# A change to a kernel

A Trainium2 kernel in raw Bass for eight cores. Each change is traced through the code before it is run; then its result is given, and at the end why.

## The inputs

From the reference program:

~~~python
kernel_name = 'mk_macaron_d1_jaxref_1024_24bc87'
def setup_inputs(seed: int = 0):
    np.random.seed(seed)
    _w = jnp.asarray
    def _L0_attn_setup():
        import jax, jax.numpy as jnp
        import numpy as np
        NUM_LANDMARKS = 64
        key = jax.random.key(seed)
        ks = jax.random.split(key, 4)
        B, S, D = (4, 4096, 1024)
        init = 0.02
        return {'hidden_states': jax.random.normal(ks[0], (B, S, D), dtype=jnp.float32), 'Wq': jax.random.normal(ks[1], (D, D), dtype=jnp.float32) * init, 'bq': jnp.zeros((D,), dtype=jnp.float32), 'Wk': jax.random.normal(ks[2], (D, D), dtype=jnp.float32) * init, 'bk': jnp.zeros((D,), dtype=jnp.float32), 'Wv': jax.random.normal(ks[3], (D, D), dtype=jnp.float32) * init, 'bv': jnp.zeros((D,), dtype=jnp.float32)}
    _L0_attn_in = _L0_attn_setup()
    def _L0_ffn_setup():
        import jax, jax.numpy as jnp
        import numpy as np
        B, S, D = (4, 512, 1024)
        E, K, H = (64, 8, 256)
        ES, HS = (2, 2048)
        key = jax.random.key(seed)
        ks = jax.random.split(key, 8)
        scale = 0.02
        rn = lambda k, shape, s: jax.random.normal(k, shape, jnp.float32) * s
        return {'x': rn(ks[0], (B, S, D), 1.0), 'router_w': rn(ks[1], (D, E), scale), 'router_b': jnp.zeros((E,), jnp.float32), 'w1': rn(ks[2], (E, D, H), scale), 'b1': jnp.zeros((E, H), jnp.float32), 'w2': rn(ks[3], (E, H, D), scale), 'b2': jnp.zeros((E, D), jnp.float32), 'sw1': rn(ks[4], (ES, D, HS), scale), 'sb1': jnp.zeros((ES, HS), jnp.float32), 'sw2': rn(ks[5], (ES, HS, D), scale), 'sb2': jnp.zeros((ES, D), jnp.float32)}
    _L0_ffn_in = _L0_ffn_setup()
    _d = {
        "L0_attn_hidden_states": _L0_attn_in["hidden_states"],
        "L0_attn_Wq": _L0_attn_in["Wq"],
        "L0_attn_bq": _L0_attn_in["bq"],
        "L0_attn_Wk": _L0_attn_in["Wk"],
        "L0_attn_bk": _L0_attn_in["bk"],
        "L0_attn_Wv": _L0_attn_in["Wv"],
        "L0_attn_bv": _L0_attn_in["bv"],
        "L0_ffn_router_w": _L0_ffn_in["router_w"],
        "L0_ffn_router_b": _L0_ffn_in["router_b"],
        "L0_ffn_w1": _L0_ffn_in["w1"],
        "L0_ffn_b1": _L0_ffn_in["b1"],
        "L0_ffn_w2": _L0_ffn_in["w2"],
        "L0_ffn_b2": _L0_ffn_in["b2"],
        "L0_ffn_sw1": _L0_ffn_in["sw1"],
        "L0_ffn_sb1": _L0_ffn_in["sb1"],
        "L0_ffn_sw2": _L0_ffn_in["sw2"],
        "L0_ffn_sb2": _L0_ffn_in["sb2"],
    }
    _x0 = _d["L0_attn_hidden_states"]
    _d["L0_attn_hidden_states"] = jax.random.normal(jax.random.fold_in(jax.random.key(seed), 1), (8, 2048, 1024), dtype=_x0.dtype)
    del _x0
    return _d
~~~

## The kernel

This version passes the check below. Parts that the changes do not touch are left out, as marked.

~~~python
import numpy as np
import ml_dtypes
import contextlib
import concourse.bass as bass
import concourse.mybir as mybir
from concourse.bass_utils import run_bass_kernel_spmd
F32 = mybir.dt.float32
BF16 = mybir.dt.bfloat16
F16 = mybir.dt.float16
I32 = mybir.dt.int32
U32 = mybir.dt.uint32
AF = mybir.ActivationFunctionType
ALU = mybir.AluOpType
AX = mybir.AxisListType
B, S, D = 8, 2048, 1024
E, TOPK, H = 64, 8, 256
ES, HS = 2, 2048
L = 64
EPS = 1e-5
NST = 3
NT = S // 128
NDK = D // 128
NTL = S * TOPK // 128 + E - 1
NTP = NTL + 1
TILE_OF = [s // NST + (s % NST) * (NTP // NST) for s in range(NTP)]
SKIP = 100000.0
WSO, XGO, XTO, HTO, MO, CWTO = 0, 8192, 14336, 18432, 19456, 21504
SWO, HO, YO, SMO, UBO, ARENA = 25600, 66560, 74752, 87040, 91136, 97280
RTO = 10240
NSW = 4
NCG = 10
CASTS_AFTER = {5: 2, 7: 6, 9: 2, 11: 6, 13: 2, 15: 5}
C_I192, C_I64, C_KV, C_TOKV, C_IOP, C_AP4, C_F32 = 0, 192, 256, 272, 288, 289, 293
C_ID, C_LTRI, C_ONE, C_128, C_SU, C_TU, C_BF = 0, 128, 256, 384, 512, 576, 640
C_IDH, C_I128H, C_I192H, C_ONEH, C_SEL, C_F16 = 0, 128, 256, 448, 576, 960
def sw_place():
    slot, fill, seen = [], [], [0] * NSW
    for gb in range(32):
        s = gb % NSW if gb < 16 else (gb + 2) % NSW
        seen[s] += 1
        slot.append(s)
        fill.append(seen[s])
    return slot, fill
def shared_units(f, c):
    out = []
    for tc in range(4):
        out += [("S1", f, c, tc, hb) for hb in range(8)]
        out += [("S2", f, c, tc, ts, dc) for ts in range(4) for dc in range(2)]
    return out
def frees(u):
    f, c, tc = u[1:4]
    if tc != 3:
        return []
    if u[0] == "S1":
        return [c * 4 + u[4] // 4] if u[4] % 4 == 3 else []
    return [c * 4 + 2, c * 4 + 3] if u[4:] == (3, 1) else []
def make_plan():
    plan = []
    casts = [("CAST", i) for i in range(32)]
    def unit(u):
        plan.append(u)
        for b in frees(u):
            gb = u[1] * 16 + b + NSW
            if gb < 16 * (u[1] + 1):
                plan.append(("SW", gb))
                for _ in range(CASTS_AFTER.get(gb, 0)):
                    plan.append(casts.pop(0))
    def route(f):
        return ([("CNT", f), ("END", f), ("VPOS", f), ("WSEL", f)]
                + [("FIND", f, k) for k in range(TOPK)]
                + [("SLOT", f), ("CWT", f, 0), ("CWT", f, 1)]
                + [("INV", f, t) for t in range(NT)] + [("TIDX", f)])
    def ffn(f):
        ln = 2 * f
        for g in range(4):
            plan.append(("LNS", ln, g))
            plan.extend(("LNA", ln, t) for t in range(4 * g, 4 * g + 4))
            plan.append(("LOG", f, g))
            us = shared_units(f, 0)[16 * g:16 * g + 16]
            for u in us[:8]:
                unit(u)
            plan.append(("TOP", f, g))
            for u in us[8:]:
                unit(u)
        rest = shared_units(f, 1) + shared_units(f, 2)
        per = 2 if f == 0 else 1
        for it in route(f):
            plan.append(it)
            for u in rest[:per]:
                unit(u)
            rest = rest[per:]
        if f == 0:
            for u in rest + shared_units(f, 3):
                unit(u)
            rest = []
        assert not casts
        plan.extend(("UG", f, j) for j in range(3))
        plan.extend(("WG", f, j) for j in range(NST))
        for j in range(2):
            plan.append(("T", f, j))
            plan.append(("UG", f, j + 3))
        n, done = len(rest), 0
        for s in range(NTL):
            plan.append(("M1", f, s))
            if s + 2 < NTL:
                plan.append(("T", f, s + 2))
                if s + 5 < NTL:
                    plan.append(("UG", f, s + 5))
            while done < n * (2 * s + 1) // (2 * NTL):
                unit(rest[done])
                done += 1
            plan.append(("M2", f, s))
            if s + NST < NTL:
                plan.append(("WG", f, s + NST))
            while done < n * (2 * s + 2) // (2 * NTL):
                unit(rest[done])
                done += 1
            if f == 0 and s == NTL // 2:
                plan.append(("WK",))
                plan.append(("WV",))
        last = shared_units(f, 3) if f == 1 else []
        plan.extend(("CG", f, n) for n in range(NCG))
        for u in last[:16]:
            unit(u)
        for g in range(4):
            for u in last[16 * g + 16:16 * g + 32]:
                unit(u)
            for n in range(32 * g, 32 * g + 32):
                plan.append(("COMB", f, n))
                if n + NCG < 128:
                    plan.append(("CG", f, n + NCG))
            if f == 0:
                plan.append(("LNS", 1, g))
                plan.extend(("LNA", 1, t) for t in range(4 * g, 4 * g + 4))
    def attention():
        for t in range(NT + 1):
            if t < NT:
                plan.append(("K", t))
            if t >= 1:
                plan.append(("KL", t - 1))
        plan.append(("WQ",))
        plan.append(("KLE",))
        for t in range(NT + 2):
            if t < NT:
                plan.append(("V", t))
                plan.append(("KT", t))
            if 0 <= t - 1 < NT:
                plan.append(("K2", t - 1))
            if t >= 2:
                plan.append(("MID", t - 2))
        plan.append(("MIDE",))
        plan.extend(("SW", gb) for gb in range(16, 18))
        for t in range(NT + 3):
            if t < NT:
                plan.append(("Q", t))
            if 0 <= t - 1 < NT:
                plan.append(("QT", t - 1))
            if 0 <= t - 2 < NT:
                plan.append(("K1", t - 2))
            if t >= 3:
                plan.append(("O", t - 3))
        plan.extend(("SW", gb) for gb in range(18, 20))
    plan.append(("LOAD",))
    plan.extend(("SW", gb) for gb in range(NSW))
    plan.append(("XIN",))
    plan.extend(casts[:9])
    del casts[:9]
    ffn(0)
    attention()
    ffn(1)
    return plan
def build_nc():
    nc = bass.Bass("TRN2", target_bir_lowering=False)
    stack = contextlib.ExitStack()
    def din(name, shape, dt=F32):
        return nc.dram_tensor(name, list(shape), dt, kind="ExternalInput").ap()
    x_in = din("x", (S, D))
    wqkv = [din(n, (128, NDK * D)) for n in ("wq", "wk", "wv")]
    bqkv_in = din("bqkv", (3, D))
    wr_in = din("wr", (128, NDK * E))
    rb_in = din("rb", (1, E))
    w1_in = din("w1", (E * 128, NDK * H))
    w2_in = din("w2", (E * 128, 2 * D))
    b1_in = din("b1", (E, H))
    b2x_in = din("b2x", (E + ES, D))
    sw_in = din("sw", (16, 128, 4096))
    sb1_in = din("sb1", (128, 32))
    cf32_in = din("cf32", (128, C_F32))
    cbf_in = din("cbf", (128, C_BF), BF16)
    cf16_in = din("cf16", (128, C_F16), F16)
    x_out = nc.dram_tensor("out", [S, D], F32, kind="ExternalOutput").ap()
    wbf = nc.dram_tensor("wbf", [E * 128, NDK * H + 2 * D], BF16, kind="Internal").ap()
    u_dram = nc.dram_tensor("u_dram", [S, D], BF16, kind="Internal").ap()
    y_dram = nc.dram_tensor("y_dram", [NTL * 128, D], F32, kind="Internal").ap()
    def sb(name, shape, dt):
        return stack.enter_context(nc.sbuf_tensor(name, list(shape), dt))
    x_sb = sb("x_sb", (128, NT * D), F32)
    uT = sb("uT", (128, NDK * S), BF16)
    arena = sb("arena", (128, ARENA // 2), BF16)
    cf32 = sb("cf32_sb", (128, C_F32), F32)
    cbf = sb("cbf_sb", (128, C_BF), BF16)
    cf16 = sb("cf16_sb", (128, C_F16), F16)
    wr = sb("wr_sb", (128, NDK * E), BF16)
    rb = sb("rb_sb", (1, E), F16)
    b1 = sb("b1_sb", (E, H), F32)
    b2x = sb("b2x_sb", (E + ES, D), F16)
    sb1 = sb("sb1_sb", (128, 32), F32)
    bqkv = sb("bqkv_sb", (3, D), F16)
    tidx = sb("tidx", (128, NTP), I32)
    widx = sb("widx", (128, NTP), I32)
    b1sel = sb("b1sel", (128, 2 * NTP), F32)
    sidx = sb("sidx", (128, NT * TOPK), I32)
    wts = sb("wts", (128, NT * TOPK), F32)
    st = sb("st", (128, 48), F32)
    mv = sb("mv", (128, 2 * NT), F32)
    rstd = sb("rstd", (128, NT), F32)
    sd = sb("sd", (128, NT), F32)
    nm = sb("nm", (128, NT), F32)
    sme = sb("sme", (128, NT), F32)
    rk = sb("rk", (128, NT), F32)
    rq = sb("rq", (128, NT), F32)
    rc = sb("rc", (128, NT), F32)
    cnt = sb("cnt", (64, 4), F32)
    ge = sb("ge", (64, 16), F32)
    tileb = sb("tileb", (64, 1), BF16)
    tl128 = sb("tl128", (64, 128), BF16)
    def view(off, nbytes, dt=BF16):
        v = arena[:, off // 2:(off + nbytes) // 2]
        return v if dt == BF16 else v.bitcast(dt)
    ws = [view(WSO, 8192), view(SMO, 8192), view(SWO + 32768, 8192)]
    xg = [view(XGO + 2048 * i, 2048) for i in range(3)]
    xgT = [view(XTO + 2048 * i, 2048) for i in range(2)]
    hT = [view(HTO + 512 * i, 512) for i in range(2)]
    M = view(MO, 2048)
    cwT = view(CWTO, 4096, F16)
    swt = [view(SWO + 8192 * i, 8192) for i in range(NSW)]
    hsh = view(HO, 8192)
    yt = [view(YO + 4096 * i, 4096, F32) for i in range(3)]
    ub = [view(UBO + 2048 * i, 2048) for i in range(3)]
    ybk = [view(o + 4096 * i, 4096, F32) for o, n in ((0, 4), (YO, 4), (SWO + 32768, 2)) for i in range(n)]
    ex, exm, oh = (view(YO + 4096 * i, 4096, F32) for i in range(3))
    cwd = view(YO + 8192, 2048, F16)
    slotf, ixf, m8, hif, lof = (view(SMO + 512 * i, 512, F32) for i in range(5))
    ix8 = view(SMO + 512 * 5, 512, U32)
    hii, loi = view(SMO + 512 * 6, 512, I32), view(SMO + 512 * 7, 512, I32)
    ind = view(RTO, 384)
    ind2, oneh, wrow, same = (view(RTO + 384 + 768 * i, 768, F32) for i in range(4))
    Bm = [view(640 * i, 256, F16) for i in range(16)]
    Am = [view(640 * i + 256, 384, F16) for i in range(16)]
    wk_t, wv_t = view(SWO, 16384), view(SWO + 16384, 16384)
    kn = ([view(SWO + 32768 + 2048 * i, 2048, F16) for i in range(4)]
          + [view(HO + 2048 * i, 2048, F16) for i in range(4)]
          + [view(YO + 2048 * i, 2048, F16) for i in range(8)])
    ktq = [view(2048 * i, 2048, F16) for i in range(2)]
    k3 = [view(4096 + 2048 * i, 2048, F16) for i in range(2)]
    qn = [view(XGO + 2048 * i, 2048, F16) for i in range(3)]
    klT = view(XTO, 1024, F16)
    midb = view(XTO + 2048, 2048, F16)
    k1s = [view(HTO + 256 * i, 256, F16) for i in range(2)]
    k2s = [view(HTO + 512 + 128 * i, 128, F16) for i in range(2)]
    apr = [view(MO + 8 * i, 8, F16) for i in range(2)]
    p01 = stack.enter_context(nc.psum_tensor("p01", [128, 1024], F32))
    p23 = stack.enter_context(nc.psum_tensor("p23", [128, 1024], F32))
    p45 = stack.enter_context(nc.psum_tensor("p45", [128, 1024], F32))
    p6 = stack.enter_context(nc.psum_tensor("p6", [128, 512], F32))
    p7 = stack.enter_context(nc.psum_tensor("p7", [128, 512], F32))
    def sem(name):
        return stack.enter_context(nc.semaphore(name))
    d_x = [sem(f"d_x{g}") for g in range(4)]
    d_cst, d_cw = sem("d_cst"), sem("d_cw")
    d_sw = [sem(f"d_sw{i}") for i in range(NSW)]
    d_cast, d_u = sem("d_cast"), [sem(f"d_u{i}") for i in range(3)]
    d_xg = [sem(f"d_xg{i}") for i in range(3)]
    d_w = [sem(f"d_w{i}") for i in range(NST)]
    d_y = [sem(f"d_y{i}") for i in range(3)]
    d_cg = [sem(f"d_cg{k}") for k in range(NCG)]
    d_wk, d_wv, d_wq, d_out = sem("d_wk"), sem("d_wv"), sem("d_wq"), sem("d_out")
    dve_ms = sem("dve_ms")
    pe_tr, act_tr = sem("pe_tr"), sem("act_tr")
    pe_log, pe_cnt, pe_end, pe_v, pe_w, pe_inv = (sem(f"pe_{n}") for n in ("log", "cnt", "end", "v", "w", "inv"))
    pe_s1, pe_s2, pe_m1, pe_m2 = (sem(f"pe_{n}") for n in ("s1", "s2", "m1", "m2"))
    pe_l, pe_kl, pe_k2, pe_mid, pe_k1, pe_o = (sem(f"pe_{n}") for n in ("l", "kl", "k2", "mid", "k1", "o"))
    act_sd, dve_var = sem("act_sd"), sem("dve_var")
    act_e, act_s1, act_h, act_ex = (sem(f"act_{n}") for n in ("e", "s1", "h", "ex"))
    act_kl, act_k2, act_mid, act_k1 = (sem(f"act_{n}") for n in ("kl", "k2", "mid", "k1"))
    v_ = sem("dve_self")
    dve_u, dve_nm, dve_top, dve_cnt, dve_ind, dve_w = (sem(f"dve_{n}") for n in ("u", "nm", "top", "cnt", "ind", "w"))
    dve_cwd, dve_inv, dve_tidx, dve_y, dve_s2 = (sem(f"dve_{n}") for n in ("cwd", "inv", "tidx", "y", "s2"))
    dve_cb, dve_mx, dve_r, dve_k3, dve_o = (sem(f"dve_{n}") for n in ("cb", "mx", "r", "k3", "o"))
    plan = make_plan()
    tr = {}
    for it in plan:
        if it[0] in ("LNA", "T", "KT", "QT", "CWT", "WSEL"):
            tr[it] = len(tr) + 1
    sw_slot, sw_fill = sw_place()
    among = set()
    for f in range(2):
        a, b = plan.index(("M1", f, 0)), plan.index(("M2", f, NTL - 1))
        among |= {it for it in plan[a:b] if it[0] == "S2"}
    s2_before = [sum(1 for it in plan[:plan.index(("M1", f, 0))] if it[0] == "S2") for f in range(2)]
    def bank_s2(it):
        return p45[:, 0:512] if it in among else p45[:, (n2(*it[1:]) % 2) * 512:(n2(*it[1:]) % 2) * 512 + 512]
    def n1(f, c, tc, hb):
        return ((f * 4 + c) * 4 + tc) * 8 + hb + 1
    def n2(f, c, tc, ts, dc):
        return ((f * 4 + c) * 4 + tc) * 8 + ts * 2 + dc + 1
    def xt(t, dc=None):
        return x_sb[:, t * D:(t + 1) * D] if dc is None else x_sb[:, t * D + dc * 512:t * D + dc * 512 + 512]
    def uTt(t, dk):
        return uT[:, dk * S + t * 128:dk * S + t * 128 + 128]
    def r3(ap, b):
        return ap.rearrange("p (a b) -> p a b", b=b)
    def pl(i):
        return p01 if i % 2 == 0 else p23
    with nc.Block() as blk:
        @blk.sync
        def _(e):
            for it in plan:
                k = it[0]
                if k == "LOAD":
                    xs = x_in.rearrange("(t p) d -> p t d", p=128)
                    for g in range(4):
                        e.dma_start(out=r3(x_sb[:, g * 4096:(g + 1) * 4096], D),
                                    in_=xs[:, g * 4:g * 4 + 4, :]).then_inc(d_x[g], 16)
                        if g == 0:
                            for dst, src in ((cbf, cbf_in), (cf16, cf16_in), (cf32, cf32_in), (b1, b1_in), (sb1, sb1_in)):
                                e.dma_start(out=dst[:, :], in_=src).then_inc(d_cst, 16)
                elif k == "LNA" and it[1] != 1:
                    a = it[1] * NT + it[2]
                    e.wait_ge(dve_u, a + 1)
                    e.dma_start(out=u_dram[it[2] * 128:it[2] * 128 + 128, :], in_=ub[a % 3]).then_inc(d_u[a % 3], 16)
                elif k == "M2":
                    n = it[1] * NTL + it[2]
                    e.wait_ge(dve_y, 2 * n + 2)
                    r = TILE_OF[it[2]] * 128
                    e.dma_start(out=y_dram[r:r + 128, :], in_=yt[n % 3]).then_inc(d_y[n % 3], 16)
                elif k == "COMB" and it[1] == 1 and it[2] % TOPK == TOPK - 1:
                    t = it[2] // TOPK
                    e.wait_ge(dve_cb, 128 + t * 8 + 8)
                    e.dma_start(out=x_out[t * 128:t * 128 + 128, :], in_=xt(t)).then_inc(d_out, 16)
            e.wait_ge(d_out, 16 * NT)
        @blk.gpsimd
        def _(e):
            top_u, top_w, top_y = e.to_reg(S - 1), e.to_reg(E * 128 - 1), e.to_reg(NTL * 128 - 1)
            for it in plan:
                k = it[0]
                if k == "LOAD":
                    for dst, src in ((wr, wr_in), (rb, rb_in), (b2x, b2x_in), (bqkv, bqkv_in)):
                        e.dma_start(out=dst[:, :], in_=src).then_inc(d_cw, 16)
                elif k == "SW":
                    gb = it[1]
                    f, b = gb // 16, gb % 16
                    if b >= NSW:
                        pb = b - NSW
                        if pb % 4 < 2:
                            e.wait_ge(pe_s1, n1(f, pb // 4, 3, 3 + 4 * (pb % 4)))
                        else:
                            e.wait_ge(pe_s2, n2(f, pb // 4, 3, 3, 1))
                    elif f == 1:
                        e.wait_ge(pe_mid, NT)
                        if b >= 2:
                            e.wait_ge(pe_l, 3 * NT)
                    s = sw_slot[gb]
                    e.dma_start(out=r3(swt[s], 1024), in_=r3(sw_in[b, :, :], 1024)).then_inc(d_sw[s], 16)
                elif k == "XIN":
                    for g in range(4):
                        e.wait_ge(d_x[g], 16)
                elif k == "CAST":
                    r, h = (it[1] // 2) * 512, it[1] % 2
                    e.dma_start(out=wbf[r:r + 512, h * 2048:h * 2048 + 2048],
                                in_=(w2_in if h else w1_in)[r:r + 512, :]).then_inc(d_cast, 16)
                elif k == "UG":
                    f, j = it[1:]
                    n = f * NTL + j
                    if j == 0:
                        e.wait_ge(dve_tidx, f + 1)
                        e.wait_ge(dve_ms, 4)
                        for i in range(3):
                            e.wait_ge(d_u[i], 16 * sum(1 for a in range(2 * NT * f, 2 * NT * f + NT) if a % 3 == i)
                                      + (16 * sum(1 for a in range(NT) if a % 3 == i) if f else 0))
                    if j >= 3:
                        e.wait_ge(pe_tr, tr["T", f, j - 3])
                    e.indirect_dma_start(out=xg[n % 3], out_offset=None, in_=u_dram,
                                         in_offset=bass.IndirectOffsetOnAxis(ap=tidx[:, j:j + 1].bitcast(U32), axis=0),
                                         bounds_check=top_u, oob_is_err=False).then_inc(d_xg[n % 3], 16)
                elif k == "WG":
                    f, j = it[1:]
                    n = f * NTL + j
                    if j == 0:
                        e.wait_ge(dve_w, f + 1)
                        e.wait_ge(pe_inv, NT * (f + 1))
                        e.wait_ge(d_cast, 16 * 32)
                    if j >= NST:
                        e.wait_ge(pe_m2, 2 * (n - NST + 1))
                    e.indirect_dma_start(out=ws[j % NST], out_offset=None, in_=wbf,
                                         in_offset=bass.IndirectOffsetOnAxis(ap=widx[:, j:j + 1].bitcast(U32), axis=0),
                                         bounds_check=top_w, oob_is_err=False).then_inc(d_w[j % NST], 16)
                elif k == "CG":
                    f, c = it[1:]
                    if c == 0:
                        e.wait_ge(pe_m2, 2 * NTL * (f + 1))
                        for i in range(3):
                            e.wait_ge(d_y[i], 16 * sum(1 for n in range(NTL * (f + 1)) if n % 3 == i))
                    if c >= NCG:
                        e.wait_ge(dve_cb, f * 128 + c - NCG + 1)
                    e.indirect_dma_start(out=ybk[c % NCG], out_offset=None, in_=y_dram,
                                         in_offset=bass.IndirectOffsetOnAxis(ap=sidx[:, c:c + 1].bitcast(U32), axis=0),
                                         bounds_check=top_y, oob_is_err=False).then_inc(d_cg[c % NCG], 16)
                elif k == "WK":
                    e.wait_ge(pe_s1, n1(0, 3, 3, 7))
                    e.dma_start(out=r3(wk_t, D), in_=r3(wqkv[1], D)).then_inc(d_wk, 16)
                elif k == "WV":
                    e.wait_ge(pe_s2, n2(0, 3, 3, 3, 1))
                    e.dma_start(out=r3(wv_t, D), in_=r3(wqkv[2], D)).then_inc(d_wv, 16)
                elif k == "WQ":
                    e.wait_ge(pe_l, NT)
                    e.dma_start(out=r3(wk_t, D), in_=r3(wqkv[0], D)).then_inc(d_wq, 16)
        @blk.tensor
        def _(e):
            ident, ltri, ones = cbf[:, C_ID:C_ID + 128], cbf[:, C_LTRI:C_LTRI + 128], cbf[:, C_ONE:C_ONE + 128]
            identh = cf16[:, C_IDH:C_IDH + 128]
            su, tu = cbf[0:64, C_SU:C_SU + 64], cbf[0:64, C_TU:C_TU + 64]
            v128 = cbf[0:64, C_128:C_128 + 128]
            one1 = cf16[0:1, C_ONEH:C_ONEH + 128]
            p6b, p6h = p6[:, :].bitcast(BF16), p6[:, :].bitcast(F16)
            e.wait_ge(d_cst, 16 * 5)
            e.wait_ge(d_cw, 16 * 4)
            def mm(out, lhsT, rhs, start, stop):
                return e.matmul(out=out, lhsT=lhsT, rhs=rhs, start=start, stop=stop, skip_group_check=True)
            def proj(t, w, i, which):
                for dk in range(NDK):
                    for h in range(2):
                        mm(pl(i)[:, h * 512:h * 512 + 512], uTt(t, dk), w[:, dk * D + h * 512:dk * D + h * 512 + 512],
                           dk == 0, False)
                sel = cf16[0:3, C_SEL + 128 * which:C_SEL + 128 * which + 128]
                for h in range(2):
                    ins = mm(pl(i)[:, h * 512:h * 512 + 512], sel, bqkv[:, h * 512:h * 512 + 512], False, True)
                return ins
            def transposes(src, dst, idn, n):
                for dk in range(8):
                    ins = e.transpose(out=dst[:, dk * 128:dk * 128 + 128], in_=src[:, dk * n:dk * n + n], identity=idn)
                return ins
            for it in plan:
                k = it[0]
                if k in ("LNA", "T", "KT", "QT", "CWT", "WSEL") and tr[it] > 1:
                    e.wait_ge(act_tr, tr[it] - 1)
                if k == "LNA":
                    a = it[1] * NT + it[2]
                    e.wait_ge(dve_u, a + 1)
                    transposes(ub[a % 3], p6b, ident, 128).then_inc(pe_tr, 1)
                elif k == "LOG":
                    f, g = it[1:]
                    e.wait_ge(act_tr, tr["LNA", 2 * f, 4 * g + 3])
                    if f * 4 + g > 0:
                        e.wait_ge(act_e, f * 4 + g)
                    for t in range(4 * g, 4 * g + 4):
                        o = p7[:, (t % 4) * 64:(t % 4) * 64 + 64]
                        for dk in range(NDK):
                            mm(o, uTt(t, dk), wr[:, dk * 64:dk * 64 + 64], dk == 0, False)
                        ins = mm(o, one1, rb[:, :], False, True)
                    ins.then_inc(pe_log, 1)
                elif k == "CNT":
                    f = it[1]
                    e.wait_ge(dve_top, 4 * f + 4)
# ... lines 465 to 511 left out
                elif k == "S2":
                    f, c, tc, ts, dc = it[1:]
                    n = n2(f, c, tc, ts, dc)
                    e.wait_ge(act_s1, n1(f, c, tc, 7))
                    if n > 2:
                        e.wait_ge(dve_s2, n - 1 if it in among or c == 3 and tc == 0 else n - 2)
                    o = bank_s2(it)
                    if c == 3:
# ... lines 520 to 523 left out
                    for hk in range(8):
# ... lines 525 to 527 left out
                        ins = mm(o, hsh[:, hk * 512 + ts * 128:hk * 512 + ts * 128 + 128],
                                 swt[sw_slot[gb]][:, (hk % 4) * D + dc * 512:(hk % 4) * D + dc * 512 + 512],
                                 hk == 0 and c != 3, hk == 7)
                    ins.then_inc(pe_s2, 1)
                elif k == "T":
                    f, j = it[1:]
                    n = f * NTL + j
                    e.wait_ge(d_xg[n % 3], 16 * (n // 3 + 1))
                    transposes(xg[n % 3], p6b, ident, 128).then_inc(pe_tr, 1)
                elif k == "M1":
                    f, j = it[1:]
                    n = f * NTL + j
                    e.wait_ge(act_tr, tr["T", f, j])
                    e.wait_ge(d_w[j % NST], 16 * (j // NST + 1 + f * ((NTL + NST - 1 - j % NST) // NST)))
                    if j == 0:
                        e.wait_ge(dve_s2, s2_before[f])
                    for hk in range(2):
                        if n > 0:
                            e.wait_ge(act_h, 2 * (n - 1) + hk + 1)
                        o = p45[:, 512:640] if hk else p7[:, 0:128]
                        for dk in range(NDK):
                            ins = mm(o, ws[j % NST][:, dk * H + hk * 128:dk * H + hk * 128 + 128],
                                     xgT[n % 2][:, dk * 128:dk * 128 + 128], dk == 0, dk == NDK - 1)
                        ins.then_inc(pe_m1, 1)
                elif k == "M2":
                    f, j = it[1:]
                    n = f * NTL + j
                    for hk in range(2):
                        e.wait_ge(act_h, 2 * n + hk + 1)
# ... lines 557 to 563 left out
                elif k == "K":
# ... lines 565 to 568 left out
                    if t >= 2:
                        e.wait_ge(act_ex, t - 1)
                    proj(t, wk_t, t, 1).then_inc(pe_l, 1)
                elif k == "KL":
                    t = it[1]
                    e.wait_ge(dve_r, t + 1)
                    for dk in range(NDK):
                        ins = mm(p7[:, dk * 64 + 4 * t:dk * 64 + 4 * t + 4], kn[t][:, dk * 128:dk * 128 + 128], apr[t % 2], True, True)
                    ins.then_inc(pe_kl, 1)
                elif k == "V":
# ... lines 579 to 581 left out
                    if t < 2:
                        e.wait_ge(act_ex, 15 + t)
                    else:
                        e.wait_ge(dve_k3, t - 1)
                    proj(t, wv_t, t, 2).then_inc(pe_l, 1)
                elif k == "KT":
                    transposes(kn[it[1]], p6h, identh, 128).then_inc(pe_tr, 1)
                elif k == "K2":
                    t = it[1]
# ... lines 591 to 594 left out
                    for dk in range(NDK):
                        ins = mm(p7[:, 0:64], ktq[t % 2][:, dk * 128:dk * 128 + 128], klT[:, dk * 64:dk * 64 + 64], dk == 0, dk == NDK - 1)
                    ins.then_inc(pe_k2, 1)
                elif k == "MID":
# ... lines 599 to 601 left out
                    for h in range(2):
                        ins = mm(p45[0:64, h * 512:h * 512 + 512], k2s[t % 2], k3[t % 2][:, h * 512:h * 512 + 512], t == 0, t == NT - 1)
                    ins.then_inc(pe_mid, 1)
                elif k == "Q":
# ... lines 606 to 608 left out
                    if t < 2:
                        e.wait_ge(dve_k3, 15 + t)
                    else:
                        e.wait_ge(act_ex, NT + t - 1)
                    proj(t, wk_t, t, 0).then_inc(pe_l, 1)
                elif k == "QT":
                    t = it[1]
                    e.wait_ge(act_ex, NT + t + 1)
                    transposes(qn[t % 3], p6h, identh, 128).then_inc(pe_tr, 1)
                elif k == "K1":
                    t = it[1]
                    e.wait_ge(act_tr, tr["QT", t])
                    if t == 0:
                        e.wait_ge(act_k2, NT)
                    else:
                        e.wait_ge(act_k1, t)
                    for dk in range(NDK):
                        ins = mm(p7[0:64, 0:128], klT[:, dk * 64:dk * 64 + 64], ktq[t % 2][:, dk * 128:dk * 128 + 128], dk == 0, dk == NDK - 1)
                    ins.then_inc(pe_k1, 1)
                elif k == "O":
                    t = it[1]
                    e.wait_ge(act_k1, t + 1)
                    if t == 0:
                        e.wait_ge(act_mid, 1)
                    else:
                        e.wait_ge(dve_o, t)
                    for h in range(2):
                        ins = mm(p45[:, h * 512:h * 512 + 512], k1s[t % 2][0:64, :], midb[0:64, h * 512:h * 512 + 512], True, True)
                    ins.then_inc(pe_o, 1)
        @blk.scalar
        def _(e):
            p6b, p6h = p6[:, :].bitcast(BF16), p6[:, :].bitcast(F16)
            e.wait_ge(d_cst, 16 * 5)
            for it in plan:
# ... lines 643 to 671 left out
                elif k == "T":
                    f, j = it[1:]
                    n = f * NTL + j
                    if j >= 2:
                        e.wait_ge(pe_m1, 2 * (n - 1))
                    e.copy(out=xgT[n % 2], in_=p6b).then_inc(act_tr, 1)
                elif k == "M1":
                    f, j = it[1:]
                    n = f * NTL + j
                    if j >= 2:
                        e.wait_ge(pe_m2, 2 * (n - 1))
                    for hk in range(2):
                        e.wait_ge(pe_m1, 2 * n + hk + 1)
                        e.activation(out=hT[n % 2][:, hk * 128:hk * 128 + 128], in_=p45[:, 512:640] if hk else p7[:, 0:128],
                                     func=AF.Silu, bias=b1sel[:, hk * NTP + j:hk * NTP + j + 1], scale=1.0).then_inc(act_h, 1)
                elif k == "K":
                    t = it[1]
                    e.wait_ge(dve_mx, t + 1)
                    e.activation(out=kn[t], in_=pl(t)[:, :], func=AF.Exp, bias=nm[:, t:t + 1], scale=1.0,
                                 accum_out=sme[:, t:t + 1]).then_inc(act_ex, 1)
                elif k == "KLE":
                    e.wait_ge(pe_kl, NT)
                    e.activation(out=klT, in_=p7[:, :], func=AF.Copy, bias=0.0, scale=1.0 / 32.0).then_inc(act_kl, 1)
                elif k == "KT":
                    t = it[1]
                    if t >= 2:
                        e.wait_ge(pe_k2, t - 1)
                    e.copy(out=ktq[t % 2], in_=p6h).then_inc(act_tr, 1)
                elif k == "K2":
                    t = it[1]
# ... lines 702 to 705 left out
                elif k == "MIDE":
                    e.wait_ge(pe_mid, NT)
                    e.copy(out=midb[0:64, :], in_=p45[0:64, :]).then_inc(act_mid, 1)
                elif k == "Q":
                    t = it[1]
                    e.wait_ge(dve_mx, NT + t + 1)
                    if t >= 3:
                        e.wait_ge(pe_tr, tr["QT", t - 3])
                    e.activation(out=qn[t % 3], in_=pl(t)[:, :], func=AF.Exp, bias=nm[:, t:t + 1], scale=1.0,
                                 accum_out=sme[:, t:t + 1]).then_inc(act_ex, 1)
                elif k == "QT":
                    t = it[1]
                    if t >= 2:
                        e.wait_ge(pe_k1, t - 1)
                    e.copy(out=ktq[t % 2], in_=p6h).then_inc(act_tr, 1)
                elif k == "K1":
                    t = it[1]
# ... lines 723 to 727 left out
        def _(e):
# ... lines 729 to 732 left out
            for it in plan:
                k = it[0]
                if k == "LOAD":
                    e.memset(view(0, 14336), 0.0).then_inc(dve_ms, 1)
                    e.memset(view(SMO, 8192), 0.0).then_inc(dve_ms, 1)
                    e.memset(view(SWO + 32768, 8192), 0.0).then_inc(dve_ms, 1)
                    e.memset(cwT[64:66, :], 1.0).then_inc(dve_ms, 1)
                    e.wait_ge(dve_ms, 4)
                elif k == "LNS":
# ... lines 742 to 744 left out
                    elif ln == 1:
                        e.wait_ge(dve_cb, 32 * g + 32)
                    else:
                        e.wait_ge(dve_o, 4 * g + 4)
                    for t in range(4 * g, 4 * g + 4):
# ... lines 750 to 890 left out
                elif k == "S2":
                    f, c, tc, ts, dc = it[1:]
                    n = n2(f, c, tc, ts, dc)
                    e.wait_ge(pe_s2, n)
                    if c > 0:
                        e.wait_ge(dve_s2, n - 32)
                    x = xt(tc * 4 + ts, dc)
                    e.scalar_tensor_tensor(out=x, in0=bank_s2(it), scalar=0.5, in1=x,
                                           op0=ALU.mult, op1=ALU.add).then_inc(dve_s2, 1)
                elif k == "M2":
                    f, j = it[1:]
                    n = f * NTL + j
                    if n >= 3:
                        e.wait_ge(d_y[n % 3], 16 * (n // 3))
# ... lines 905 to 907 left out
                elif k == "COMB":
                    f, c = it[1:]
                    t, n = c // TOPK, f * 128 + c
                    if c % TOPK == 0:
                        e.wait_ge(dve_s2, n2(f, 3, t // 4, t % 4, 1))
                    else:
                        e.wait_ge(dve_cb, n)
                    e.wait_ge(d_cg[c % NCG], 16 * (c // NCG + 1 + f * ((128 + NCG - 1 - c % NCG) // NCG)))
                    e.scalar_tensor_tensor(out=xt(t), in0=ybk[c % NCG], scalar=wts[:, c:c + 1], in1=xt(t),
                                           op0=ALU.mult, op1=ALU.add).then_inc(dve_cb, 1)
                elif k == "K" or k == "Q":
                    t = it[1]
                    i = t if k == "K" else NT + t
                    e.wait_ge(pe_l, t + 1 if k == "K" else 2 * NT + t + 1)
                    e.tensor_reduce(out=nm[:, t:t + 1], in_=pl(t)[:, :], axis=AX.X, op=ALU.max, negate=True).then_inc(dve_mx, 1)
                    if t > 0:
                        e.wait_ge(act_ex, i)
                        r = rk if k == "K" else rq
                        e.reciprocal(out=r[:, t - 1:t], in_=sme[:, t - 1:t]).then_inc(v_, 1)
                        own += 1
                        if k == "K":
                            e.wait_ge(v_, own)
                            if t >= 3:
                                e.wait_ge(pe_kl, t - 2)
                            e.tensor_scalar(out=apr[(t - 1) % 2], in0=cf32[:, C_AP4:C_AP4 + 4], scalar1=rk[:, t - 1:t],
                                            scalar2=None, op0=ALU.mult).then_inc(dve_r, 1)
                    if t == NT - 1:
                        e.wait_ge(act_ex, i + 1)
                        e.reciprocal(out=(rk if k == "K" else rq)[:, t:t + 1], in_=sme[:, t:t + 1]).then_inc(v_, 1)
                        own += 1
                        if k == "K":
                            e.wait_ge(v_, own)
                            e.wait_ge(pe_kl, t - 1)
                            e.tensor_scalar(out=apr[t % 2], in0=cf32[:, C_AP4:C_AP4 + 4], scalar1=rk[:, t:t + 1], scalar2=None,
                                            op0=ALU.mult).then_inc(dve_r, 1)
                elif k == "V":
                    t = it[1]
                    e.wait_ge(pe_l, NT + t + 1)
                    if t >= 2:
                        e.wait_ge(pe_mid, t - 1)
                    e.scalar_tensor_tensor(out=k3[t % 2], in0=kn[t], scalar=rk[:, t:t + 1], in1=pl(t)[:, :], op0=ALU.mult,
                                           op1=ALU.mult).then_inc(dve_k3, 1)
                elif k == "O":
# ... lines 951 to 957 left out
_NC_CACHE = None
# ... lines 959 to 983 left out
def kernel(L0_attn_hidden_states, L0_attn_Wq, L0_attn_bq, L0_attn_Wk, L0_attn_bk,
# ... lines 985 to 988 left out
    if _NC_CACHE is None:
        _NC_CACHE = build_nc()
    nc = _NC_CACHE
    def f32(a):
        return np.ascontiguousarray(np.asarray(a, dtype=np.float32))
    def rows(w):
        return f32(f32(w).reshape(NDK, 128, -1).transpose(1, 0, 2).reshape(128, -1))
# ... lines 996 to 1019 left out
~~~

## The check

Each version is built for the chip and then run in the instruction-level simulator with its race detector on. The run must end, and the outputs must be finite and agree with the reference within bounds. A version can fail by a data race, a semaphore race, a deadlock, NaN or inf, wrong values, a read of memory that it has not written, or a refusal by the build. The simulator fills memory that was never written with NaN and refuses most reads of bytes that still belong to an earlier tile.

## Change 1, to the kernel above

~~~diff
--- before.py
+++ after.py
@@ -28,7 +28,7 @@
 SWO, HO, YO, SMO, UBO, ARENA = 25600, 66560, 74752, 87040, 91136, 97280
 RTO = 10240
 NSW = 4
-NCG = 10
+NCG = 8
 CASTS_AFTER = {5: 2, 7: 6, 9: 2, 11: 6, 13: 2, 15: 5}
 C_I192, C_I64, C_KV, C_TOKV, C_IOP, C_AP4, C_F32 = 0, 192, 256, 272, 288, 289, 293
 C_ID, C_LTRI, C_ONE, C_128, C_SU, C_TU, C_BF = 0, 128, 256, 384, 512, 576, 640
@@ -83,14 +83,15 @@
             for u in us[8:]:
                 unit(u)
         rest = shared_units(f, 1) + shared_units(f, 2)
-        per = 2 if f == 0 else 1
+        per = 2
         for it in route(f):
             plan.append(it)
             for u in rest[:per]:
                 unit(u)
             rest = rest[per:]
+        rest = rest + shared_units(f, 3)
         if f == 0:
-            for u in rest + shared_units(f, 3):
+            for u in rest:
                 unit(u)
             rest = []
         assert not casts
@@ -117,14 +118,8 @@
                 done += 1
             if f == 0 and s == NTL // 2:
                 plan.append(("WK",))
-                plan.append(("WV",))
-        last = shared_units(f, 3) if f == 1 else []
         plan.extend(("CG", f, n) for n in range(NCG))
-        for u in last[:16]:
-            unit(u)
         for g in range(4):
-            for u in last[16 * g + 16:16 * g + 32]:
-                unit(u)
             for n in range(32 * g, 32 * g + 32):
                 plan.append(("COMB", f, n))
                 if n + NCG < 128:
@@ -132,12 +127,14 @@
             if f == 0:
                 plan.append(("LNS", 1, g))
                 plan.extend(("LNA", 1, t) for t in range(4 * g, 4 * g + 4))
+                if g == 3:
+                    plan.append(("WV",))
+                for t in range(4 * g, 4 * g + 4):
+                    plan.append(("K", t))
+                    if t > 0:
+                        plan.append(("KL", t - 1))
     def attention():
-        for t in range(NT + 1):
-            if t < NT:
-                plan.append(("K", t))
-            if t >= 1:
-                plan.append(("KL", t - 1))
+        plan.append(("KL", NT - 1))
         plan.append(("WQ",))
         plan.append(("KLE",))
         for t in range(NT + 2):
@@ -237,7 +234,7 @@
     hsh = view(HO, 8192)
     yt = [view(YO + 4096 * i, 4096, F32) for i in range(3)]
     ub = [view(UBO + 2048 * i, 2048) for i in range(3)]
-    ybk = [view(o + 4096 * i, 4096, F32) for o, n in ((0, 4), (YO, 4), (SWO + 32768, 2)) for i in range(n)]
+    ybk = [view(o + 4096 * i, 4096, F32) for o, n in ((0, 4), (YO, 4)) for i in range(n)]
     ex, exm, oh = (view(YO + 4096 * i, 4096, F32) for i in range(3))
     cwd = view(YO + 8192, 2048, F16)
     slotf, ixf, m8, hif, lof = (view(SMO + 512 * i, 512, F32) for i in range(5))
@@ -247,18 +244,16 @@
     ind2, oneh, wrow, same = (view(RTO + 384 + 768 * i, 768, F32) for i in range(4))
     Bm = [view(640 * i, 256, F16) for i in range(16)]
     Am = [view(640 * i + 256, 384, F16) for i in range(16)]
-    wk_t, wv_t = view(SWO, 16384), view(SWO + 16384, 16384)
-    kn = ([view(SWO + 32768 + 2048 * i, 2048, F16) for i in range(4)]
-          + [view(HO + 2048 * i, 2048, F16) for i in range(4)]
-          + [view(YO + 2048 * i, 2048, F16) for i in range(8)])
-    ktq = [view(2048 * i, 2048, F16) for i in range(2)]
-    k3 = [view(4096 + 2048 * i, 2048, F16) for i in range(2)]
-    qn = [view(XGO + 2048 * i, 2048, F16) for i in range(3)]
-    klT = view(XTO, 1024, F16)
-    midb = view(XTO + 2048, 2048, F16)
+    wk_t, wv_t = view(SWO, 16384), view(WSO, 16384)
+    kn = [view(o + 2048 * i, 2048, F16) for o, n in ((HO, 4), (SWO + 16384, 8), (SWO + 32768, 4)) for i in range(n)]
+    ktq = [view(YO + 2048 * i, 2048, F16) for i in range(2)]
+    k3 = [view(YO + 4096 + 2048 * i, 2048, F16) for i in range(2)]
+    qn = [view(YO + 8192 + 2048 * i, 2048, F16) for i in range(3)]
+    klT = view(XTO + 2048, 1024, F16)
+    midb = view(MO, 2048, F16)
     k1s = [view(HTO + 256 * i, 256, F16) for i in range(2)]
     k2s = [view(HTO + 512 + 128 * i, 128, F16) for i in range(2)]
-    apr = [view(MO + 8 * i, 8, F16) for i in range(2)]
+    apr = [view(HTO + 768 + 8 * i, 8, F16) for i in range(2)]
     p01 = stack.enter_context(nc.psum_tensor("p01", [128, 1024], F32))
     p23 = stack.enter_context(nc.psum_tensor("p23", [128, 1024], F32))
     p45 = stack.enter_context(nc.psum_tensor("p45", [128, 1024], F32))
@@ -295,7 +290,7 @@
     sw_slot, sw_fill = sw_place()
     among = set()
     for f in range(2):
-        a, b = plan.index(("M1", f, 0)), plan.index(("M2", f, NTL - 1))
+        a, b = plan.index(("M1", f, 0)), plan.index(("CG", f, 0))
         among |= {it for it in plan[a:b] if it[0] == "S2"}
     s2_before = [sum(1 for it in plan[:plan.index(("M1", f, 0))] if it[0] == "S2") for f in range(2)]
     def bank_s2(it):
@@ -410,7 +405,7 @@
                     e.wait_ge(pe_s1, n1(0, 3, 3, 7))
                     e.dma_start(out=r3(wk_t, D), in_=r3(wqkv[1], D)).then_inc(d_wk, 16)
                 elif k == "WV":
-                    e.wait_ge(pe_s2, n2(0, 3, 3, 3, 1))
+                    e.wait_ge(dve_cb, 128)
                     e.dma_start(out=r3(wv_t, D), in_=r3(wqkv[2], D)).then_inc(d_wv, 16)
                 elif k == "WQ":
                     e.wait_ge(pe_l, NT)
~~~

### Trace

1. The diff, hunk by hunk.
 - `NCG` goes from 10 to 8: `d_cg`, `ybk`, CG and COMB counts.
 - `per = 2` for both f. The c=3 units join `rest`, so f=1 runs them in the expert loop.
 - `("WV",)` leaves the expert loop, and the trailing `last` units go.
 - After each g of f=0's COMB, K(4g..4g+3) and KL are added. WV precedes the g=3 K items. `attention` keeps only KL(15).
 - `ybk` drops its third region. `wv_t`, `kn`, `ktq`, `k3`, `qn`, `klT`, `midb` and `apr` move.
 - `among` now ends at CG(f,0).
 - WV waits for `dve_cb` 128.

2. Plan counts. `route` holds 4+8+3+16+1 = 32 items, and `rest` starts with 128 units. At 2 per item, 64 (c=1) are used and c=2 is left. Adding c=3 gives 128. For f=0 all are emitted before `assert not casts`. The cast counts are 9+2+6+2+6+2+5 = 32, so the assert holds. For f=1, n=128, and at s=NTL-1 the second while runs to `n*(2*NTL)//(2*NTL)` = 128, so every unit is emitted before CG(1,0).

3. Could the last f=1 S2 units, emitted after the final M2, use the M1 bank? `among` now stops at CG(f,0), so they take `p45[:, 0:512]` and wait `n - 1`. M1's second half stays at `p45[:, 512:640]`, the other bank. M1 j=0 waits `dve_s2` for `s2_before[f]`, which clears that bank of earlier alternating S2. No f=1 S2 now falls after `among`, and f=0's S2 all precede M1. Closed.

4. c=3 in the f=1 expert loop. Its weights are gb 28..31, in slots 2,3,0,1, gated on `pe_s1`/`pe_s2` of c=2 units earlier in the plan. The extra `c == 3` lines are left out. Their likely operand, `cwT` (21504..25600), is filled by CWT in the route and lies outside every `ybk`. DVE adds wait `dve_s2` n-32, the same x tile one c earlier. COMB's wait on `n2(f,3,...)` is now met by earlier plan items.

5. NCG=8. `ybk` is 0..16384 and 74752..91136. For c=0 the COMB target is 16, for c=127 it is 16*16, and f=1 adds (135-r)//8 = 16 rounds for every r. CG c≥8 waits `dve_cb` for c-7. CG c=0 waits all `pe_m2` and all `d_y`, covering ws, xg, xgT and yt beneath. Counts agree.

6. Does WV overwrite live bytes? `wv_t` is 0..16384, over `ybk[0..3]`. The final f=0 COMB makes `dve_cb` 128, each COMB having waited its `d_cg`; WV waits 128. Older readers of ws[0], xg and xgT[0] were ordered by CG's `pe_m2` wait on the same queue. No K-phase view lies in this range now: `klT` is 16384..17408, `apr` 19200..19216, `midb` 19456..21504. Closed by `e.wait_ge(dve_cb, 128)`.

7. `kn`. Tiles 0..3 are 66560..74752 (`hsh`), 4..11 are 41984..58368 (`swt` slots 2,3), 12..15 are 58368..66560 (`ws[2]`). The f=0 S2 readers of hsh and slots 2,3 precede the expert loop, and M1/M2 reads of ws[2] precede K on PE. ACT writes after `dve_mx`, which follows `pe_l`. The Trainium skill's TensorE page states that MATMULs complete in program order, so `pe_l` covers those reads. CG no longer touches 58368..66560, so K during COMB does not meet a gather.

8. Does SW 16/17 land on live kn? Their slots are 18%4=2 and 19%4=3, holding kn[4..11]. The wait is `pe_mid` 16. MID(15) follows each V on DVE through `k3`, and KL and KT precede it on PE. Slots 0,1 wait `pe_l` 48, after all Q projections. Closed.

9. Attention buffers at YO: `ktq` 74752..78848, `k3` ..82944, `qn` ..89088, below UBO 91136. They overlap ybk[4..7]. KT and V follow K(15), whose `dve_mx` increment comes after all COMB and the `dve_cb` 128 wait in LNS. For f=1, DVE reuse of YO, MO and the low arena follows its `pe_o`-dependent work, after PE's reads of ktq, k3, qn, midb and wv_t. `apr` sits after `k2s[1]`, which ends at HTO+768: no overlap.

10. Uninitialised or bad stale data in f=1's skipped gathers? The memsets still precede. Am/Bm fill 0..10240 and the route views reach 13696; 13696..14336 now keeps finite bf16 wv_t. ws[2] keeps f16 exponentials, as finite bit patterns under bf16. No NaN source is added.

11. The K interleave, run by hand. Block g=0: COMB 0..31, LNS, LNA 0..3, K0, K1, KL0, K2, KL1, K3, KL2. DVE at K1 waits `act_ex` 1 (K0), makes apr[0], `dve_r`=1; PE KL0 waits 1. K3 on DVE waits `pe_kl` 1, KL0, earlier. K4 in block 1 waits `pe_kl` 2 (KL0 and KL1), available. K15 waits `pe_kl` 13, then 14; KL0..KL13 precede it. KL15 waits `dve_r` 16. No cycle among printed lines.

12. Bank and column overlap in the interleave. K uses p01/p23, KL p7, LNA p6, COMB no PSUM. M1's p7 reads are finished, since M2 waits `act_h`. KL columns `dk*64+4t` are single matmuls, so cleared written-bits harm nothing. uT columns of K(t) are only those of LNA t. Router and LNS lines are left out; any per-token `nm` columns stay disjoint.

13. Could PE's K0 wait for all sixteen LNA copies? Lines 565 to 568 are left out. A wait on LNA(1,15) there would hang PE, since that transpose is now behind K0; a wait on LNA(1,t) would not. The four lines fit either form, and the diff leaves them alone. Nothing printed shows the hang.

14. Weighing. Every printed access is ordered and every count agrees. The riskiest new access is `wv_t` over ybk[0..3], closed by `e.wait_ge(dve_cb, 128)`. The residual risk is a deadlock from the unseen K wait. The forecast is that the version passes.

Verdict before the run: it passes the check (chance of passing: 77 in 100).

### Result

The version passed the check.

## Why change 1 passed

A near version failed with a data race:

~~~text
PsumBankConflict: PSUM bank conflict (core 0): PE WRITE(p45) and the earlier DVE READ(p45) both use PSUM bank 4, partitions 0-31, and nothing orders them: the earlier instruction is DVE instruction #2205 and engine PE is only synchronized with DVE instructions through #2204.
[cut]
~~~

From that version to this one:

~~~diff
--- before.py
+++ after.py
@@ -291,5 +291,5 @@
     among = set()
     for f in range(2):
-        a, b = plan.index(("M1", f, 0)), plan.index(("M2", f, NTL - 1))
+        a, b = plan.index(("M1", f, 0)), plan.index(("CG", f, 0))
         among |= {it for it in plan[a:b] if it[0] == "S2"}
     s2_before = [sum(1 for it in plan[:plan.index(("M1", f, 0))] if it[0] == "S2") for f in range(2)]
~~~

The delicate place is the last shared unit of f=1. With 128 units and `NTL` = 191, the second-last check allows 128·381//382 = 127. Only `("S2", 1, 3, 3, 3, 1)`, n = 256, therefore follows the final M2.

In the near version `among` ends at that M2, so the unit falls outside it. Being even, it still takes `p45[:, 0:512]`, bank 4, but waits only `dve_s2` for n-2 = 254. Unit 255, inside `among`, uses the same bank, and nothing makes PE wait for its DVE read. The message names a PE write and a DVE read of bank 4. The repair adds only unit 256 to `among` and changes its wait from 254 to 255, so the pair is 256 and 255.

`plan.index(("CG", f, 0))` puts 256 into `among`, so it waits n-1 = 255. The rule, from the PSUM page and the message, is that PE and DVE may not use one bank and quadrant unordered.

The first kernel also ended `among` at M2. Its 96 units left S2 224 after M2, waiting 222, with 223 in bank 4. There 223 came before M2(189); here 255 comes after it. Likely protection was M2(190)'s left-out wait on DVE work of M2(189). Message #2204, directly before #2205, fits that.

On a chip. No chip run of this version is shown, and a pass in the simulator leaves that open.

The trace in hindsight. Step 3 decided it, but for a weaker reason: it tested M1's bank 5, while the danger was S2 255 and 256 sharing bank 4 under an n-2 wait. It did quote `n - 1` as the new wait.

Its words "the last f=1 S2 units, emitted after the final M2" are false: one unit is, n = 256. Step 14 ranks `wv_t` as riskiest, although the near run failed at `p45`. The other recounted figures hold.

Step 4's `cwT` operand is a guess over left-out lines. Steps 12 and 13 rest partly on left-out lines; the pass settles the simulator hang doubted in step 13.

To carry over. When work is moved into a loop whose units choose a PSUM bank and wait by membership of a plan slice, compute which unit falls after the slice's end, and compare its bank and wait with those of the last unit inside.
